# A change to a kernel

A Trainium2 kernel in raw Bass. Each change is traced through the code before it is run; then its result is given, and at the end why.

## The inputs

The reference program's inputs, by name, type and shape:

~~~text
x: float32 [32, 64, 512]
ctx_4096: float32 [32, 64, 512]
L0_xattn_Wq: float32 [64, 64]
L0_xattn_bq: float32 [64]
L0_xattn_Wk: float32 [64, 64]
L0_xattn_bk: float32 [64]
L0_xattn_Wv: float32 [64, 64]
L0_xattn_bv: float32 [64]
L0_xattn_Wo: float32 [64, 64]
L0_xattn_bo: float32 [64]
L0_ffn_W_gate: float32 [512, 8]
L0_ffn_b_gate: float32 [8]
L0_ffn_W_e: float32 [8, 512, 512]
L0_ffn_b_e: float32 [8, 512]
L1_xattn_Wq: float32 [512, 512]
L1_xattn_Wk: float32 [512, 128]
L1_xattn_Wv: float32 [512, 128]
L1_xattn_Wo: float32 [512, 512]
L1_ffn_w_gate: float32 [1376, 512]
L1_ffn_b_gate: float32 [1376]
L1_ffn_w_up: float32 [1376, 512]
L1_ffn_b_up: float32 [1376]
L1_ffn_w_down: float32 [512, 1376]
L1_ffn_b_down: float32 [512]
~~~

## The kernel

This version passes the check below. Parts that the changes do not touch are left out, as marked.

~~~python
import concourse.bass as bass
from concourse import mybir
from contextlib import ExitStack
F32 = mybir.dt.float32
F32R = mybir.dt.float32r
BF16 = mybir.dt.bfloat16
I32 = mybir.dt.int32
U32 = mybir.dt.uint32
ALU = mybir.AluOpType
ACT = mybir.ActivationFunctionType
AX = mybir.AxisListType
P = 128
BATCH, SEQ, DIM = 32, 64, 512
TILES = BATCH * SEQ // P
KD = DIM // P
# ... lines 16 to 19 left out
EXPERTS = 8
EW = KD * DIM
REGION = BATCH * SEQ + P
BLOCKS = 2 * TILES + EXPERTS - 1
KVH, GROUP, HD = 8, 4, 16
# ... lines 25 to 27 left out
TG = 4
def after(eng, *counts, tick):
    for n, (sem, value) in enumerate(counts):
        if not isinstance(value, int):
            eng.wait_ge(sem, value)
            if n == len(counts) - 1 or eng.engine == mybir.EngineType.SP:
                eng.sem_inc(tick, 1)
        elif value > 0:
            eng.wait_ge(sem, value)
def slot_full(t, par):
    return 16 * (t // 2 + 1) if isinstance(t, int) else t * 8 + (16 - 8 * par)
def upto(t, tiles):
    return min(t, tiles) if isinstance(t, int) else t
def pipelined(eng, tiles, stages):
    last_lag = max(lag for _, lag in stages)
    first = last_lag + 2 + last_lag % 2
    until = first + (tiles - first) // 2 * 2
    def peeled(s):
        for stage, lag in stages:
            if 0 <= s - lag < tiles:
                stage(s - lag, (s - lag) % 2)
    for s in range(first):
        peeled(s)
    with eng.Fori(first // 2, until // 2) as i:
        for odd in range(2):
            for stage, lag in stages:
                stage(2 * i + (odd - lag), (odd - lag) % 2)
    for s in range(until, tiles + last_lag):
        peeled(s)
class Ctx:
# ... lines 58 to 60 left out
    def sb(self, name, shape, dt=F32):
        return self.stack.enter_context(self.nc.sbuf_tensor(self.prefix + name, shape, dt))
    def pb(self, name):
        return self.stack.enter_context(self.nc.psum_tensor(self.prefix + name, [P, 512], F32))
# ... lines 65 to 72 left out
                first = 0
                for n in range(1, len(numbers) + 1):
                    if n == len(numbers) or numbers[n] != numbers[n - 1] + 1:
                        pool.sem_clear(range(numbers[first], numbers[n - 1] + 1))
                        first = n
def block_diagonal(ap):
    return ap[0:64, 0:64], ap[64:128, 64:128]
def layer0_phase(nc, shared, a):
    with ExitStack() as stack:
        c = Ctx(nc, stack, "a_")
        sb, pb, sem = c.sb, c.pb, c.sem
        wq, wk, wv, wo = (sb(n, [P, P]) for n in ("wq", "wk", "wv", "wo"))
        bq, bk = sb("bq", [P, 2, 64]), sb("bk", [P, 2, 64])
        bv, bo = sb("bv", [P, 1]), sb("bo", [P, 1])
        wg, bg = sb("wg", [P, KD, EXPERTS]), sb("bg", [P, EXPERTS])
        ident = sb("ident", [P, P])
        ctx_in, x_in, x_res, xn, xn2 = (sb(n, [P, 2, DIM]) for n in ("ctx_in", "x_in", "x_res", "xn", "xn2"))
        qT, kT, score, probT, attn, xT = (sb(n, [P, 2, DIM]) for n in ("qT", "kT", "score", "probT", "attn", "xT"))
        minus_half = sb("minus_half", [P, 1])
        v = sb("v", [P, 2, H0, LH + 1])
        wstage = sb("wstage", [P, 2, 1024])
        stats, mv, rstd = sb("stats", [P, 2, 6]), sb("mv", [P, 2, 2]), sb("rstd", [P, 2, 2])
# ... lines 95 to 107 stand in the diff
        counts, nblk, start, end = sb("counts", [P, 8]), sb("nblk", [P, 8]), sb("start", [P, 8]), sb("end", [P, 8])
        over, lower = sb("over", [P, 8, 16]), sb("lower", [P, 8, 8])
        blk, passed, bstart = sb("blk", [P, BLOCKS]), sb("passed", [P, BLOCKS, 8]), sb("bstart", [P, BLOCKS])
        bexp, table = sb("bexp", [P, BLOCKS]), sb("table", [P, 2, BLOCKS])
        padf, padi, shift = sb("padf", [P, 8]), sb("padi", [P, 8], I32), sb("shift", [P, 8])
# ... lines 113 to 119 stand in the diff
        ctx_loaded = [sem(f"ctx_loaded{i}") for i in range(2)]
        x_loaded = [sem(f"x_loaded{i}") for i in range(2)]
        res_loaded = [sem(f"res_loaded{i}") for i in range(2)]
        w_loaded = [sem(f"w_loaded{i}") for i in range(2)]
        x1_stored = [sem(f"x1_stored{i}") for i in range(2)]
        scattered = [sem(f"scattered{i}") for i in range(2)]
        w_hi, w_lo = sem("w_hi"), sem("w_lo")
        k_made, k_kept, q_made, q_kept = sem("k_made"), sem("k_kept"), sem("q_made"), sem("q_kept")
        v_made, v_kept, s_made, s_shifted, exp_done = sem("v_made"), sem("v_kept"), sem("s_made"), sem("s_shifted"), sem("exp_done")
        pt_made, pt_kept, o_made, o_kept = sem("pt_made"), sem("pt_kept"), sem("o_made"), sem("o_kept")
        y_made, x1_ready, xn_ready, xn2_ready = sem("y_made"), sem("x1_ready"), sem("xn_ready"), sem("xn2_ready")
        xt_made, xt_kept, l_made, both_ready = sem("xt_made"), sem("xt_kept"), sem("l_made"), sem("both_ready")
        r_made, at_ready, count_made, pad_ready, padded = sem("r_made"), sem("at_ready"), sem("count_made"), sem("pad_ready"), sem("padded")
        norm_step, norm2_step, max_step, sum_step = sem("norm_step"), sem("norm2_step"), sem("max_step"), sem("sum_step")
        mv_ready, mv2_ready, rs_step, rs2_step, rs_ready, rs2_ready = (sem(n) for n in ("mv_ready", "mv2_ready", "rs_step", "rs2_step", "rs_ready", "rs2_ready"))
        choose_step, place_step, table_step = sem("choose_step"), sem("place_step"), sem("table_step")
        sp_tick, act_tick, pool_tick, pe_tick, dve_tick = (sem(e + "_tick") for e in ("sp", "act", "pool", "pe", "dve"))
        stack.callback(c.clear)
        block = stack.enter_context(nc.Block())
        x_v = a["x"].rearrange("(t b) s d -> t (b s) d", b=2)
        c_v = a["ctx"].rearrange("(t b) s d -> t (b s) d", b=2)
        w_v = a["W_e"].rearrange("e (k p) h -> p (e k) h", p=P)
        loaded_consts = [0]
        @block.sync
        def _(sp):
# ... lines 145 to 148 left out
            for buf, w in ((wk, "Wk"), (wv, "Wv"), (wq, "Wq"), (wo, "Wo")):
                for part in block_diagonal(buf):
                    const(part, a[w])
            for buf, b in ((bk, "bk"), (bq, "bq")):
                for half in range(2):
                    const(buf[:, half, :], a[b].partition_broadcast(P))
            for buf, b in ((bv, "bv"), (bo, "bo")):
                for half in range(2):
                    const(buf[64 * half:64 * half + 64, :], a[b].rearrange("(p a) -> p a", a=1))
            const(bg[:, :], a["b_gate"].partition_broadcast(P))
            const(wg[:, :, :], a["W_gate"].rearrange("(k p) e -> p k e", p=P))
            def load_ctx(t, p):
                after(sp, (v_made, t - 1), tick=sp_tick)
                sp.dma_start(ctx_in[:, p, :], c_v[t, :, :]).then_inc(ctx_loaded[p], 16)
            def load_x(t, p):
                after(sp, (xn_ready, t - 1), tick=sp_tick)
                sp.dma_start(x_in[:, p, :], x_v[t, :, :]).then_inc(x_loaded[p], 16)
            def load_weights(t, p):
                after(sp, (w_lo, t - 1), tick=sp_tick)
                sp.dma_start(wstage[:, p, :].rearrange("p (k h) -> p k h", k=2), w_v[:, bass.ds(2 * t, 2), :]).then_inc(w_loaded[p], 16)
            def load_residual(t, p):
                after(sp, (xn2_ready, t - 1), (x1_stored[p], slot_full(t, p) - 16), tick=sp_tick)
                sp.dma_start(x_res[:, p, :], x_v[t, :, :]).then_inc(res_loaded[p], 16)
# ... lines 172 to 178 stand in the diff
                sp.dma_start(shared["xs"][bass.ds(row, P), :], zero_rows[:, :]).then_inc(padded, 16)
            sp.wait_ge(padded, 16 * EXPERTS)
            for i in range(2):
                sp.wait_ge(x1_stored[i], 8 * TILES)
        @block.gpsimd
        def _(pool):
            for buf in (wk, wv, wq, wo):
                pool.memset(buf[:, :], 0.0).then_inc(zeroed, 1)
            pool.memset(v[:, :, :, LH:LH + 1], 1.0).then_inc(made_const, 1)
            pool.memset(zero_rows[:, :], 0.0).then_inc(made_const, 1)
# ... lines 189 to 195 stand in the diff
            pool.memset(minus_half[:, :], -0.5).then_inc(made_const, 1)
            pool.memset(ident[:, :], 0.0).then_inc(ident0, 1)
            pool.memset(before[:, :], 1.0).then_inc(ident0, 1)
            pool.memset(below[:, :, :], 1.0).then_inc(ident0, 1)
            pool.wait_ge(ident0, 3)
            pool.affine_select(out=ident[:, :], in_=ident[:, :], compare_op=ALU.not_equal, fill=1.0,
                               base=0, pattern=[[-1, P]], channel_multiplier=1).then_inc(made_const, 1)
            pool.affine_select(out=before[:, :], in_=before[:, :], compare_op=ALU.is_ge, fill=0.0,
                               base=-1, pattern=[[1, P]], channel_multiplier=-1).then_inc(made_const, 1)
            pool.affine_select(out=below[:, :, :], in_=below[:, :, :], compare_op=ALU.is_ge, fill=0.0,
                               base=-1, pattern=[[1, 8], [-1, 8]], channel_multiplier=0).then_inc(made_const, 1)
            def inverse_deviation(t, m, r, step, done):
                pool.tensor_scalar(m[:, 1:2], m[:, 1:2], EPS, None, ALU.add).then_inc(step, 1)
                after(pool, (step, 2 * t + 1), tick=pool_tick)
                pool.tensor_tensor(r[:, 0:1], m[:, 1:2], minus_half[:, :], ALU.pow).then_inc(step, 1)
                after(pool, (step, 2 * t + 2), tick=pool_tick)
                pool.tensor_scalar(r[:, 1:2], m[:, 0:1], -1.0, r[:, 0:1], ALU.mult, ALU.mult).then_inc(done, 1)
            def scale_x(t, p):
                after(pool, (mv_ready, t + 1), (xn_ready, t - 1), tick=pool_tick)
                inverse_deviation(t, mv[:, p, :], rstd[:, p, :], rs_step, rs_ready)
            def scale_x1(t, p):
                after(pool, (mv2_ready, t + 1), (xn2_ready, t - 1), tick=pool_tick)
                inverse_deviation(t, mv2[:, p, :], rstd2[:, p, :], rs2_step, rs2_ready)
            def low_part(t, p):
                after(pool, (w_hi, t + 1), tick=pool_tick)
                dst = bass.ds(1024 * t, 1024)
                pool.tensor_tensor(shared["w_lo"][:, dst], wstage[:, p, :], shared["w_hi"][:, dst].bitcast(F32), ALU.subtract).then_inc(w_lo, 1)
            def scatter(t, p):
                after(pool, (at_ready, t + 1), tick=pool_tick)
# ... lines 225 to 231 stand in the diff
        def _(act):
            act.wait_ge(consts_loaded, loaded_consts[0])
            act.wait_ge(made_const, N_CONST)
            def keep_v(t, p):
                after(act, (v_made, t + 1), (o_made, t - 1), tick=act_tick)
                act.activation(v[:, p, :, 0:LH], pv[:, :].rearrange("p (h l) -> p h l", h=H0), ACT.Identity, bias=bv[:, 0:1]).then_inc(v_kept, 1)
            def norm_x(t, p):
                after(act, (rs_ready, t + 1), (q_made, t - 1), tick=act_tick)
                act.activation(xn[:, p, :], x_in[:, p, :], ACT.Identity, scale=rstd[:, p, 0:1], bias=rstd[:, p, 1:2]).then_inc(xn_ready, 1)
            def norm_x1(t, p):
                after(act, (rs2_ready, t + 1), (xt_made, t - 1), (scattered[p], 2 * slot_full(t, p) - 32), tick=act_tick)
                act.activation(xn2[:, p, :], x_res[:, p, :], ACT.Identity, scale=rstd2[:, p, 0:1], bias=rstd2[:, p, 1:2]).then_inc(xn2_ready, 1)
            def exponent(t, p):
                after(act, (s_shifted, t + 1), tick=act_tick)
                act.activation(score[:, p, :], score[:, p, :], ACT.Exp, scale=SCALE0).then_inc(exp_done, 1)
            def keep_probT(t, p):
                after(act, (pt_made, t + 1), (o_made, t - 1), tick=act_tick)
                act.activation(probT[:, p, :], pt[:, :], ACT.Copy).then_inc(pt_kept, 1)
            def keep_xT(t, p):
                after(act, (xt_made, t + 1), (l_made, t - 1), tick=act_tick)
                act.activation(xT[:, p, :], pt[:, :], ACT.Copy).then_inc(xt_kept, 1)
# ... lines 253 to 278 stand in the diff
                            rows, cols = slice(64 * r, 64 * r + 64), slice(P * j + 64 * b, P * j + 64 * b + 64)
                            mm = pe.matmul(ps[rows, cols], qT[rows, p, cols], kT[rows, p, cols], start=True, stop=True)
                mm.then_inc(s_made, 1)
            def transpose_probs(t, p):
                after(pe, (exp_done, t + 1), (xt_kept, t - 1), tick=pe_tick)
                for j in range(4):
                    mm = pe.transpose(pt[:, P * j:P * j + P], score[:, p, P * j:P * j + P], ident[:, :])
                mm.then_inc(pt_made, 1)
            def make_attn(t, p):
                after(pe, (pt_kept, t + 1), (v_kept, t + 1), (o_kept, t), tick=pe_tick)
                for h in range(H0):
                    for b in range(2):
                        rows = slice(64 * b, 64 * b + 64)
                        mm = pe.matmul(po[rows, h // 4, 65 * (h % 4):65 * (h % 4) + 65], probT[rows, p, 64 * h:64 * h + 64],
# ... lines 293 to 299 stand in the diff
                for j in range(4):
                    mm = pe.transpose(pt[:, P * j:P * j + P], xn2[:, p, P * j:P * j + P], ident[:, :])
                mm.then_inc(xt_made, 1)
# ... lines 303 to 389 stand in the diff
                ins.then_inc(table_step, 1)
                dve.wait_ge(table_step, steps[0])
            def spread(ap, rows):
                return ap.rearrange("p (x e) -> p x e", x=1).to_broadcast([P, rows, 8])
# ... lines 394 to 400 stand in the diff
            then(dve.tensor_reduce(nblk[:, :], over[:, :, :], AX.X, ALU.add))
            then(dve.tensor_tensor(lower[:, :, :], below[:, :, :], spread(nblk[:, :], 8), ALU.mult))
            then(dve.tensor_reduce(start[:, :], lower[:, :, :], AX.X, ALU.add))
            then(dve.tensor_tensor(end[:, :], start[:, :], nblk[:, :], ALU.add))
            then(dve.tensor_scalar(shared["last"][:, :], end[:, 7:8], -1.0, None, ALU.add))
            then(dve.tensor_scalar(blk[:, :], blk[:, :], shared["last"][:, 0:1], None, ALU.min))
            then(dve.tensor_tensor(passed[:, :, :], each(blk[:, :], 8), spread(end[:, :], BLOCKS), ALU.is_ge))
            then(dve.tensor_reduce(bexp[:, :], passed[:, :, :], AX.X, ALU.add))
            then(dve.tensor_tensor(passed[:, :, :], passed[:, :, :], spread(nblk[:, :], BLOCKS), ALU.mult))
            then(dve.tensor_reduce(bstart[:, :], passed[:, :, :], AX.X, ALU.add))
            then(dve.tensor_tensor(bstart[:, :], blk[:, :], bstart[:, :], ALU.subtract))
            then(dve.tensor_scalar(bstart[:, :], bstart[:, :], float(P), None, ALU.mult))
            then(dve.scalar_tensor_tensor(table[:, 0, :], bexp[:, :], float(REGION), bstart[:, :], ALU.mult, ALU.add))
            then(dve.tensor_scalar(table[:, 1, :], bexp[:, :], float(DIM), None, ALU.mult))
            then(dve.tensor_copy(shared["table"][:, :, :], table[:, :, :]))
            then(dve.scalar_tensor_tensor(shift[:, :], start[:, :], float(P), region_at[:, :], ALU.mult, ALU.subtract))
            then(dve.tensor_tensor(moved[:, :, :], hot_kept[:, :, :, :].rearrange("p t k e -> p (t k) e"), spread(shift[:, :], 2 * TILES), ALU.mult))
            then(dve.tensor_reduce(at_kept2[:, :], moved[:, :, :], AX.X, ALU.add))
            then(dve.tensor_tensor(at_kept2[:, :], at_kept2[:, :], at_kept[:, :, :].rearrange("p t k -> p (t k)"), ALU.add))
            then(dve.tensor_copy(shared["y_at"][:, :], at_kept2[:, :]))
def identity(pool, buf, zeroed, made):
    pool.memset(buf[:, :], 0.0).then_inc(zeroed, 1)
    pool.wait_ge(zeroed, 1)
    pool.affine_select(out=buf[:, :], in_=buf[:, :], compare_op=ALU.not_equal, fill=1.0,
                       base=0, pattern=[[-1, P]], channel_multiplier=1).then_inc(made, 1)
def expert_phase(nc, shared, b_e):
    with ExitStack() as stack:
        c = Ctx(nc, stack, "b_")
        sb, pb, sem = c.sb, c.pb, c.sem
        bias, ident = sb("bias", [P, EXPERTS * DIM]), sb("ident", [P, P])
        rows, biased, result = sb("rows", [P, 2, DIM]), sb("biased", [P, 2, DIM]), sb("result", [P, 2, DIM])
        rowsT_hi, rowsT_lo = sb("rowsT_hi", [P, 2, DIM], F32R), sb("rowsT_lo", [P, 2, DIM], F32R)
        pt, py = [pb(f"pt{i}") for i in range(2)], [pb(f"py{i}") for i in range(2)]
# ... lines 434 to 437 left out
        sp_tick, act_tick, pe_tick, dve_tick = (sem(e + "_tick") for e in ("sp", "act", "pe", "dve"))
# ... lines 439 to 443 left out
        def _(sp):
            def load(b, p):
                row = sp.value_load(table[0:1, 0, bass.ds(b, 1)], min_val=0, max_val=EXPERTS * REGION - P)
                after(sp, (t_made, b - 1), tick=sp_tick)
                sp.dma_start(rows[:, p, :], shared["xs"][bass.ds(row, P), :]).then_inc(rows_loaded[p], 16)
# ... lines 449 to 460 left out
        def _(pe):
            pe.wait_ge(ident_made, 1)
            def transpose_rows(b, p):
                after(pe, (rows_loaded[p], slot_full(b, p)), (lo_kept, b - 1), tick=pe_tick)
                for k in range(KD):
                    mm = pe.transpose(pt[p][:, P * k:P * k + P], rows[:, p, P * k:P * k + P], ident[:, :])
                mm.then_inc(t_made, 1)
            def multiply(b, p):
                at = pe.value_load(table[0:1, 1, bass.ds(b, 1)], min_val=0, max_val=(EXPERTS - 1) * DIM)
                after(pe, (hi_kept, b + 1), (lo_kept, b + 1), (biased_made, b - 1), tick=pe_tick)
                for k in range(KD):
# ... lines 472 to 475 left out
                    mm = pe.matmul(py[p][:, :], lo, w_hi[:, cols], start=False, stop=k == KD - 1)
                mm.then_inc(y_made, 1)
            pipelined(pe, BLOCKS, [(transpose_rows, 0), (multiply, 1)])
        @block.scalar
        def _(act):
            def keep_high(b, p):
                after(act, (t_made, b + 1), (y_made, b - 1), tick=act_tick)
                act.activation(rowsT_hi[:, p, :], pt[p][:, :], ACT.Copy).then_inc(hi_kept, 1)
# ... lines 484 to 488 left out
        def _(dve):
            dve.wait_ge(bias_loaded, 16)
            def keep_low(b, p):
                after(dve, (hi_kept, b + 1), (y_made, b - 1), tick=dve_tick)
                dve.tensor_tensor(rowsT_lo[:, p, :], pt[p][:, :], rowsT_hi[:, p, :].bitcast(F32), ALU.subtract).then_inc(lo_kept, 1)
            def add_bias(b, p):
                at = dve.value_load(table[0:1, 1, bass.ds(b, 1)], min_val=0, max_val=(EXPERTS - 1) * DIM)
                after(dve, (y_made, b + 1), (result_made, b - 1), tick=dve_tick)
                dve.tensor_tensor(biased[:, p, :], py[p][:, :], bias[:, bass.ds(at, DIM)], ALU.add).then_inc(biased_made, 1)
            pipelined(dve, BLOCKS, [(keep_low, 0), (add_bias, 1)])
GUC = 2 * KD * INTER // TILES
def layer1_phase(nc, shared, a):
    with ExitStack() as stack:
        c = Ctx(nc, stack, "c_")
        sb, pb, sem = c.sb, c.pb, c.sem
        proj_hi, proj_lo = sb("proj_hi", [P, 2, KD * DIM], F32R), sb("proj_lo", [P, 2, KD * DIM], F32R)
        wk, wv = sb("wk", [P, KD, P]), sb("wv", [P, KD, P])
        ident, minus_half, own_head = sb("ident", [P, P]), sb("minus_half", [P, 1]), sb("own_head", [P, KVH])
        stage = sb("stage", [P, 2, 1024])
        x_in, x_out, xn, qT, attn, ctxT = (sb(n, [P, 2, DIM]) for n in ("x_in", "x_out", "xn", "qT", "attn", "ctxT"))
        y_in, y_at = sb("y_in", [P, 2, 2, DIM]), sb("y_at", [P, 2, 2], I32)
        xT_hi, xT_lo, aT_hi, aT_lo = (sb(n, [P, 2, DIM], F32R) for n in ("xT_hi", "xT_lo", "aT_hi", "aT_lo"))
        kT, keys, values = sb("kT", [P, 2, P]), sb("keys", [P, 2, 2, DIM]), sb("values", [P, 2, 2, 4, 2, HD + 1])
        score, probT = sb("score", [P, 2, DIM]), sb("probT", [P, 2, DIM])
        smax, rsum = sb("smax", [P, 2, KVH]), sb("rsum", [P, 2, 2, KVH, 1])
        stats, mv, rstd = sb("stats", [P, 2, 6]), sb("mv", [P, 2, 2]), sb("rstd", [P, 2, 2])
        n_out, stats3, mv3, rstd3 = sb("n_out", [P, 2, DIM]), sb("stats3", [P, 2, 6]), sb("mv3", [P, 2, 2]), sb("rstd3", [P, 2, 2])
        ps, pt, po = ([pb(f"{n}{i}") for i in range(2)] for n in ("ps", "pt", "po"))
# ... lines 517 to 527 left out
        x1_loaded, ctx_loaded, y_loaded, gu_loaded, x2_stored, x2_loaded, x3_stored = (
            [sem(f"{n}{i}") for i in range(2)] for n in ("x1_loaded", "ctx_loaded", "y_loaded", "gu_loaded", "x2_stored", "x2_loaded", "x3_stored"))
        sp_tick, act_tick, pool_tick, pe_tick, dve_tick = (sem(e + "_tick") for e in ("sp", "act", "pool", "pe", "dve"))
# ... lines 531 to 536 left out
        def _(sp):
            for n in range(4):
# ... lines 539 to 542 left out
                if n == 1:
                    sp.dma_start(wk[:, :, :], a["Wk"].rearrange("(k p) n -> p k n", p=P)).then_inc(weights_loaded, 16)
                    sp.dma_start(wv[:, :, :], a["Wv"].rearrange("(k p) n -> p k n", p=P)).then_inc(weights_loaded, 16)
            def load_x1(t, p):
                after(sp, (xn_ready, t - 1), (x2_stored[p], slot_full(t, p) - 16), tick=sp_tick)
                sp.dma_start(x_in[:, p, :], shared["x1"][t, :, :]).then_inc(x1_loaded[p], 16)
            def load_ctx(t, p):
                after(sp, (kv_made, t - 1), tick=sp_tick)
                sp.dma_start(ctxT[:, p, :], a["ctxT"][t, :, :]).then_inc(ctx_loaded[p], 16)
# ... lines 552 to 556 left out
            def store_x2(t, p):
                after(sp, (x2_ready, t + 1), tick=sp_tick)
                sp.dma_start(shared["x2"][t, :, :], x_in[:, p, :]).then_inc(x2_stored[p], 16)
# ... lines 560 to 569 left out
            for i in range(2):
                sp.wait_ge(n_stored[i], 8 * TILES)
                sp.wait_ge(x3_stored[i], 8 * TILES)
        @block.gpsimd
        def _(pool):
# ... lines 575 to 583 left out
            pool.affine_select(out=ident[:, :], in_=ident[:, :], compare_op=ALU.not_equal, fill=1.0,
                               base=0, pattern=[[-1, P]], channel_multiplier=1).then_inc(const_made, 1)
            pool.affine_select(out=own_head[:, :], in_=own_head[:, :], compare_op=ALU.is_ge, fill=0.0,
                               base=0, pattern=[[-HD, KVH]], channel_multiplier=1).then_inc(zeroed, 1)
            pool.wait_ge(zeroed, 4)
            pool.affine_select(out=own_head[:, :], in_=own_head[:, :], compare_op=ALU.is_ge, fill=0.0,
                               base=HD - 1, pattern=[[HD, KVH]], channel_multiplier=-1).then_inc(const_made, 1)
# ... lines 591 to 598 left out
            def add_first(t, p):
                after(pool, (x1_loaded[p], slot_full(t, p)), (y_loaded[p], 2 * slot_full(t, p)), tick=pool_tick)
                pool.tensor_tensor(x_in[:, p, :], x_in[:, p, :], y_in[:, p, 0, :], ALU.add).then_inc(x2_added, 1)
            def inverse_deviation(t, m, r, step, done):
                pool.tensor_scalar(m[:, 1:2], m[:, 1:2], EPS, None, ALU.add).then_inc(step, 1)
                after(pool, (step, 2 * t + 1), tick=pool_tick)
                pool.tensor_tensor(r[:, 0:1], m[:, 1:2], minus_half[:, :], ALU.pow).then_inc(step, 1)
                after(pool, (step, 2 * t + 2), tick=pool_tick)
                pool.tensor_scalar(r[:, 1:2], m[:, 0:1], -1.0, r[:, 0:1], ALU.mult, ALU.mult).then_inc(done, 1)
# ... lines 608 to 613 left out
            def spread_keys(t, p):
                after(pool, (kt_kept, t + 1), (s_made, 4 * t - 4), tick=pool_tick)
                for b in range(2):
                    pool.tensor_tensor(keys[:, p, b, :].rearrange("p (h e) -> p h e", h=KVH),
                                       kT[:, p, 64 * b:64 * b + 64].rearrange("p (x e) -> p x e", x=1).to_broadcast([P, KVH, 64]),
                                       own_head[:, :].rearrange("p (h x) -> p h x", x=1).to_broadcast([P, KVH, 64]), ALU.mult).then_inc(keys_ready, 1)
            def low_part(t, p):
                after(pool, (gu_hi, t + 1), tick=pool_tick)
                dst = bass.ds(GUC * t, GUC)
                pool.tensor_tensor(shared["gu_lo"][:, dst], stage[:, p, 0:GUC], shared["gu_hi"][:, dst].bitcast(F32), ALU.subtract).then_inc(gu_lo, 1)
            pipelined(pool, TILES, [(gather, 0), (add_first, 1), (low_part, 2), (scale_x2, 1), (scale_x3, 4), (spread_keys, 2)])
        @block.scalar
        def _(act):
# ... lines 627 to 629 left out
            def keep_kT(t, p):
                after(act, (kv_made, t + 1), (keys_ready, 2 * t - 2), tick=act_tick)
                act.activation(kT[:, p, :], pg[:, 0:P], ACT.Copy).then_inc(kt_kept, 1)
            def norm_x(t, p):
                after(act, (rs_ready, t + 1), (xt_made, t - 1), tick=act_tick)
                act.activation(xn[:, p, :], x_in[:, p, :], ACT.Identity, scale=rstd[:, p, 0:1], bias=rstd[:, p, 1:2]).then_inc(xn_ready, 1)
# ... lines 636 to 641 left out
            def keep_q(t, p):
                after(act, (q_made, t + 1), (s_made, 4 * t - 4), tick=act_tick)
                act.activation(qT[:, p, :].rearrange("p (b g q) -> p g b q", b=2, g=GROUP),
                               ph[:, :].rearrange("p (g b q) -> p g b q", g=GROUP, b=2), ACT.Copy).then_inc(q_kept, 1)
            def exponent(i):
                def stage_(t, p):
                    after(act, (s_shifted, 4 * t + i + 1), tick=act_tick)
                    act.activation(score[:, i % 2, :], score[:, i % 2, :], ACT.Exp, scale=SCALE1).then_inc(exp_done, 1)
                return stage_
            def keep_probT(i):
                def stage_(t, p):
                    after(act, (pt_made, 4 * t + i + 1), (o_made, 4 * t + i - 1), tick=act_tick)
                    act.activation(probT[:, i % 2, :], pt[i % 2][:, :], ACT.Copy).then_inc(pt_kept, 1)
# ... lines 655 to 659 left out
            def high_part(t, p):
# ... lines 661 to 666 left out
        def _(pe):
# ... lines 668 to 670 left out
            def transpose_x(t, p):
                after(pe, (xn_ready, t + 1), (kt_kept, t + 1), (v_kept, 4 * t + 4), tick=pe_tick)
                for k in range(KD):
                    mm = pe.transpose(pg[:, P * k:P * k + P], xn[:, p, P * k:P * k + P], ident[:, :])
                mm.then_inc(xt_made, 1)
            def make_q(t, p):
                after(pe, (xhi_kept, t + 1), (xlo_kept, t + 1), (x3_ready, t - 1), tick=pe_tick)
                for g in range(GROUP):
                    out = ph[:, P * g:P * g + P]
                    for k in range(KD):
# ... lines 681 to 683 left out
                        mm = pe.matmul(out, proj_lo[:, 0, cols], xT_hi[:, p, xs], start=False, stop=k == KD - 1)
                mm.then_inc(q_made, 1)
            def make_kv(t, p):
                after(pe, (ctx_loaded[p], slot_full(t, p)), (alo_kept, t - 1), tick=pe_tick)
                rows = ctxT[:, p, :].rearrange("p (k n) -> p k n", k=KD)
                for k in range(KD):
                    pe.matmul(pg[:, 0:P], wk[:, k, :], rows[:, k, :], start=k == 0, stop=k == KD - 1)
                for k in range(KD):
                    mm = pe.matmul(pg[:, P:2 * P], rows[:, k, :], wv[:, k, :], start=k == 0, stop=k == KD - 1)
                mm.then_inc(kv_made, 1)
            def scores(i):
                def stage_(t, p):
                    after(pe, (q_kept, t + 1), (keys_ready, 2 * t + 2), (s_shifted, 4 * t + i - 1), tick=pe_tick)
                    pe.matmul(ps[i % 2][:, :], qT[:, p, P * i:P * i + P], keys[:, p, i // 2, :], start=True, stop=True).then_inc(s_made, 1)
                return stage_
            def transpose_probs(i):
                def stage_(t, p):
                    after(pe, (exp_done, 4 * t + i + 1), (pt_kept, 4 * t + i - 1), tick=pe_tick)
                    for j in range(4):
                        mm = pe.transpose(pt[i % 2][:, P * j:P * j + P], score[:, i % 2, P * j:P * j + P], ident[:, :])
                    mm.then_inc(pt_made, 1)
                return stage_
            def attend(i):
                def stage_(t, p):
                    b = i // 2
                    after(pe, (pt_kept, 4 * t + i + 1), (o_kept, 2 * t + b - 1), tick=pe_tick)
                    for j in range(4):
                        at = 136 * (i % 2) + 34 * j
                        mm = pe.matmul(po[b][:, at:at + 34], probT[:, i % 2, P * j:P * j + P],
                                       values[:, p, b, j, :, :].rearrange("p r d -> p (r d)"), start=True, stop=True)
                    mm.then_inc(o_made, 1)
                return stage_
            def transpose_attn(t, p):
                after(pe, (o_kept, 2 * t + 2), (xlo_kept, upto(t + 2, TILES)), tick=pe_tick)
                for i in range(4):
                    mm = pe.transpose(pg[:, P * i:P * i + P], attn[:, p, P * i:P * i + P], ident[:, :])
                mm.then_inc(at_made, 1)
            def project(t, p):
# ... lines 722 to 728 left out
                mm.then_inc(w_made, 1)
# ... lines 730 to 733 left out
        def _(dve):
            dve.wait_ge(const_made, N_CONST)
            for n in range(4):
                dve.wait_ge(proj_hi_made, n + 1)
                cols = slice(1024 * (n % 2), 1024 * (n % 2) + 1024)
                dve.tensor_tensor(proj_lo[:, n // 2, cols], stage[:, n % 2, :], proj_hi[:, n // 2, cols].bitcast(F32), ALU.subtract).then_inc(proj_lo_made, 1)
            def add_second(t, p):
                after(dve, (x2_added, t + 1), (rs_ready, t - 1), tick=dve_tick)
                dve.tensor_tensor(x_in[:, p, :], x_in[:, p, :], y_in[:, p, 1, :], ALU.add).then_inc(x2_ready, 1)
                after(dve, (x2_ready, t + 1), tick=dve_tick)
                dve.bn_stats(stats[:, p, :], x_in[:, p, :]).then_inc(stat_step, 1)
                after(dve, (stat_step, t + 1), tick=dve_tick)
                dve.bn_aggr(mv[:, p, :], stats[:, p, :]).then_inc(mv_ready, 1)
            def keep_low_x(t, p):
                after(dve, (xhi_kept, t + 1), (q_made, t - 1), tick=dve_tick)
                dve.tensor_tensor(xT_lo[:, p, :], pg[:, :], xT_hi[:, p, :].bitcast(F32), ALU.subtract).then_inc(xlo_kept, 1)
# ... lines 750 to 755 left out
            def shift_scores(i):
                def stage_(t, p):
# ... lines 758 to 760 left out
                    dve.tensor_reduce(smax[:, i % 2, :], rows, AX.X, ALU.max).then_inc(max_step, 1)
                    after(dve, (max_step, n + 1), (pt_made, n - 1), tick=dve_tick)
                    peak = smax[:, i % 2, :].rearrange("p (h x) -> p h x", x=1).to_broadcast([P, KVH, 64])
                    dve.tensor_tensor(score[:, i % 2, :].rearrange("p (h e) -> p h e", h=KVH), rows, peak, ALU.subtract).then_inc(s_shifted, 1)
                return stage_
            def keep_attn(b):
                def stage_(t, p):
# ... lines 768 to 770 left out
                    dve.reciprocal(rsum[:, b, :, :, :], heads[:, :, :, HD:HD + 1]).then_inc(sum_step, 1)
                    after(dve, (sum_step, n + 1), (at_made, t - 1), tick=dve_tick)
                    dve.tensor_tensor(attn[:, p, 256 * b:256 * b + 256].rearrange("p (c h d) -> p c h d", c=2, h=KVH), heads[:, :, :, 0:HD],
                                      rsum[:, b, :, :, :].to_broadcast([P, 2, KVH, HD]), ALU.mult).then_inc(o_kept, 1)
                return stage_
            def keep_low_attn(t, p):
                after(dve, (ahi_kept, t + 1), (w_made, t - 1), tick=dve_tick)
                order = "p (g b q) -> p b g q"
                dve.tensor_tensor(aT_lo[:, p, :].rearrange(order, g=GROUP, b=2), pg[:, :].rearrange("p (b g q) -> p b g q", b=2, g=GROUP),
                                  aT_hi[:, p, :].bitcast(F32).rearrange(order, g=GROUP, b=2), ALU.subtract).then_inc(alo_kept, 1)
# ... lines 781 to 789 left out
def ffn_phase(nc, shared, a, out):
    TOK, GROUPS, LAST = TG * P, TILES // TG, NI - 1
    with ExitStack() as stack:
        c = Ctx(nc, stack, "d_")
        sb, pb, sem = c.sb, c.pb, c.sem
# ... lines 795 to 797 left out
        stage, n_in, x_res = sb("stage", [P, 2, DIM]), sb("n_in", [P, TG, DIM]), sb("x_res", [P, TG, DIM])
# ... lines 799 to 810 left out
        sp_tick, act_tick, pool_tick, pe_tick, dve_tick = (sem(e + "_tick") for e in ("sp", "act", "pool", "pe", "dve"))
# ... lines 812 to 990 left out
def build(nc, a, out, phases=4):
    with ExitStack() as stack:
        def sb(name, shape, dt=F32):
            return stack.enter_context(nc.sbuf_tensor(name, shape, dt))
# ... lines 995 to 1003 left out
        with ExitStack() as moe:
            shared["w_hi"] = moe.enter_context(nc.sbuf_tensor("expert_w_hi", [P, EXPERTS * EW], F32R))
# ... lines 1006 to 1031 left out
    both = np.stack([a.pop("L1_ffn_w_gate"), a.pop("L1_ffn_w_up")])
# ... lines 1033 to 1049 left out
~~~

## The check

Each version is built for the chip and then run in the instruction-level simulator with its race detector on. The run must end, and the outputs must be finite and agree with the reference within bounds. A version can fail by a data race, a semaphore race, a deadlock, NaN or inf, wrong values, a read of memory that it has not written, or a refusal by the build. The simulator fills memory that was never written with NaN and refuses most reads of bytes that still belong to an earlier tile.

## Change 1, to the kernel above

~~~diff
--- before.py
+++ after.py
@@ -95,13 +95,13 @@
         stats2, mv2, rstd2 = sb("stats2", [P, 2, 6]), sb("mv2", [P, 2, 2]), sb("rstd2", [P, 2, 2])
         smax = sb("smax", [P, 2, 8])
         rsum = sb("rsum", [P, 2, 2, 4, 1])
-        logit, peak8, turn = sb("logit", [P, 2, 8]), sb("peak8", [P, 2, 2]), sb("turn", [P, 2, 8])
+        logit, top8, chosen = sb("logit", [P, 2, 8]), sb("top8", [P, 2, 8]), sb("chosen", [P, 2, 8], U32)
         both, rank = sb("both", [P, 2, 8], BF16), sb("rank", [P, 2, 8])
         picked = sb("picked", [P, 2, 2, 8])
         ati = sb("ati", [P, 2, 2], I32)
         seen = sb("seen", [P, 8])
         seenb = sb("seenb", [P, 8], BF16)
-        from_last, region_at = sb("from_last", [P, 8]), sb("region_at", [P, 8])
+        expert_no, region_at = sb("expert_no", [P, 8]), sb("region_at", [P, 8])
         before, ones = sb("before", [P, P], BF16), sb("ones", [P, P], BF16)
         zero_rows = sb("zero_rows", [P, DIM])
         k128, below = sb("k128", [P, 8, 16]), sb("below", [P, 8, 8])
@@ -113,7 +113,7 @@
         at_kept2 = sb("at_kept2", [P, 2 * TILES])
         moved = sb("moved", [P, TILES * 2, 8])
         at_kept, hot_kept = sb("at_kept", [P, TILES, 2]), sb("hot_kept", [P, TILES, 2, 8])
-        pk, pq, pv, ps, pt, py = (pb(n) for n in ("pk", "pq", "pv", "ps", "pt", "py"))
+        pkq, pv, ps, pt, py, pr = (pb(n) for n in ("pkq", "pv", "ps", "pt", "py", "pr"))
         po = stack.enter_context(nc.psum_tensor("a_po", [P, 2, 512], F32))
         N_CONST = 13
         consts_loaded, zeroed, ident0, made_const = sem("consts_loaded"), sem("zeroed"), sem("ident0"), sem("made_const")
@@ -172,7 +172,7 @@
             def store_x1(t, p):
                 after(sp, (x1_ready, t + 1), tick=sp_tick)
                 sp.dma_start(shared["x1"][t, :, :], x_res[:, p, :]).then_inc(x1_stored[p], 16)
-            pipelined(sp, TILES, [(load_x, 0), (load_ctx, 1), (load_weights, 1), (store_x1, 5), (load_residual, 3)])
+            pipelined(sp, TILES, [(load_x, 0), (load_ctx, 0), (load_weights, 1), (store_x1, 5), (load_residual, 3)])
             sp.wait_ge(pad_ready, 1)
             for e in range(EXPERTS):
                 row = sp.value_load(padi[0:1, e:e + 1], min_val=0, max_val=EXPERTS * REGION - P)
@@ -189,7 +189,7 @@
             pool.memset(ones[:, :], 1.0).then_inc(made_const, 1)
             pool.memset(seenb[:, :], 0.0).then_inc(made_const, 1)
             pool.memset(seen[:, :], 0.0).then_inc(made_const, 1)
-            for buf, pattern, base in ((from_last, [[-1, 8]], 8), (region_at, [[REGION, 8]], 0),
+            for buf, pattern, base in ((expert_no, [[1, 8]], 0), (region_at, [[REGION, 8]], 0),
                                        (k128, [[0, 8], [P, 16]], 0), (blk, [[1, BLOCKS]], 0)):
                 pool.iota(buf[:], pattern, base=base, channel_multiplier=0,
                           allow_small_or_imprecise_dtypes=True).then_inc(made_const, 1)
@@ -225,7 +225,7 @@
                 for k in range(2):
                     pool.indirect_dma_start(out=shared["xs"], out_offset=bass.IndirectOffsetOnAxis(ap=ati[:, p, k:k + 1], axis=0),
                                             in_=xn2[:, p, :], in_offset=None).then_inc(scattered[p], 16)
-            pipelined(pool, TILES, [(scale_x, 0), (scale_x1, 3), (scatter, 4), (low_part, 2)])
+            pipelined(pool, TILES, [(scatter, 5), (scale_x1, 3), (scale_x, 0), (low_part, 2)])
             for i in range(2):
                 pool.wait_ge(scattered[i], 16 * TILES)
         @block.scalar
@@ -253,26 +253,26 @@
             def high_part(t, p):
                 after(act, (w_loaded[p], slot_full(t, p)), tick=act_tick)
                 act.activation(shared["w_hi"][:, bass.ds(1024 * t, 1024)], wstage[:, p, :], ACT.Copy).then_inc(w_hi, 1)
-            pipelined(act, TILES, [(keep_v, 1), (keep_probT, 2), (norm_x1, 3), (exponent, 1), (norm_x, 0), (keep_xT, 3), (high_part, 1)])
+            pipelined(act, TILES, [(keep_xT, 4), (keep_probT, 2), (keep_v, 1), (high_part, 1), (norm_x1, 3), (exponent, 1), (norm_x, 0)])
         @block.tensor
         def _(pe):
             pe.wait_ge(consts_loaded, loaded_consts[0])
             pe.wait_ge(made_const, N_CONST)
             def make_k(t, p):
-                after(pe, (ctx_loaded[p], slot_full(t, p)), (k_kept, t), tick=pe_tick)
+                after(pe, (ctx_loaded[p], slot_full(t, p)), (q_kept, t), tick=pe_tick)
                 for j in range(4):
-                    mm = pe.matmul(pk[:, P * j:P * j + P], ctx_in[:, p, P * j:P * j + P], wk[:, :], start=True, stop=True)
+                    mm = pe.matmul(pkq[:, P * j:P * j + P], ctx_in[:, p, P * j:P * j + P], wk[:, :], start=True, stop=True)
                 mm.then_inc(k_made, 1)
             def make_v(t, p):
                 after(pe, (v_kept, t), tick=pe_tick)
                 pe.matmul(pv[:, :], wv[:, :], ctx_in[:, p, :], start=True, stop=True).then_inc(v_made, 1)
             def make_q(t, p):
-                after(pe, (xn_ready, t + 1), (q_kept, t), tick=pe_tick)
+                after(pe, (xn_ready, t + 1), (k_kept, t + 1), tick=pe_tick)
                 for j in range(4):
-                    mm = pe.matmul(pq[:, P * j:P * j + P], xn[:, p, P * j:P * j + P], wq[:, :], start=True, stop=True)
+                    mm = pe.matmul(pkq[:, P * j:P * j + P], xn[:, p, P * j:P * j + P], wq[:, :], start=True, stop=True)
                 mm.then_inc(q_made, 1)
             def make_scores(t, p):
-                after(pe, (q_kept, t + 1), (k_kept, t + 1), (s_shifted, t), tick=pe_tick)
+                after(pe, (q_kept, t + 1), (s_shifted, t), tick=pe_tick)
                 for j in range(4):
                     for b in range(2):
                         for r in range(2):
@@ -293,7 +293,7 @@
                                        v[rows, p, h, :], start=True, stop=True)
                 mm.then_inc(o_made, 1)
             def project(t, p):
-                after(pe, (o_kept, t + 1), (both_ready, t), tick=pe_tick)
+                after(pe, (o_kept, t + 1), (x1_ready, t), tick=pe_tick)
                 pe.matmul(py[:, :], wo[:, :], attn[:, p, :], start=True, stop=True).then_inc(y_made, 1)
             def transpose_x(t, p):
                 after(pe, (xn2_ready, t + 1), (pt_kept, upto(t + 2, TILES)), tick=pe_tick)
@@ -303,87 +303,93 @@
             def make_logits(t, p):
                 after(pe, (xt_kept, t + 1), (at_ready, t), tick=pe_tick)
                 for j in range(4):
-                    mm = pe.matmul(py[:, 0:8], xT[:, p, P * j:P * j + P], wg[:, j, :], start=j == 0, stop=j == 3)
+                    mm = pe.matmul(pr[:, 0:8], xT[:, p, P * j:P * j + P], wg[:, j, :], start=j == 0, stop=j == 3)
                 mm.then_inc(l_made, 1)
             def make_rank(t, p):
-                after(pe, (both_ready, t + 1), (at_ready, t), (x1_ready, upto(t + 2, TILES)), tick=pe_tick)
-                pe.matmul(py[:, 0:8], before[:, :], both[:, p, :], start=True, stop=False)
-                pe.matmul(py[:, 0:8], ones[:, :], seenb[:, :], start=False, stop=True).then_inc(r_made, 1)
-            pipelined(pe, TILES, [(make_k, 1), (make_v, 1), (make_q, 1), (project, 3), (transpose_probs, 2),
-                                  (make_scores, 1), (make_rank, 4), (transpose_x, 3), (make_attn, 2), (make_logits, 3)])
+                after(pe, (both_ready, t + 1), (at_ready, t), tick=pe_tick)
+                pe.matmul(pr[:, 0:8], before[:, :], both[:, p, :], start=True, stop=False)
+                pe.matmul(pr[:, 0:8], ones[:, :], seenb[:, :], start=False, stop=True).then_inc(r_made, 1)
+            pipelined(pe, TILES, [(transpose_x, 4), (make_q, 1), (project, 3), (make_rank, 5), (make_logits, 4), (transpose_probs, 2), (make_v, 1),
+                                  (make_scores, 1), (make_attn, 2), (make_k, 0)])
             pe.wait_ge(at_ready, TILES)
-            pe.matmul(py[:, 0:8], ones[:, :], seenb[:, :], start=True, stop=True).then_inc(count_made, 1)
+            pe.matmul(pr[:, 0:8], ones[:, :], seenb[:, :], start=True, stop=True).then_inc(count_made, 1)
         @block.vector
         def _(dve):
             dve.wait_ge(consts_loaded, loaded_consts[0])
             dve.wait_ge(made_const, N_CONST)
-            def statistics(t, x, st, m, step, done):
-                dve.bn_stats(st, x).then_inc(step, 1)
-                after(dve, (step, t + 1), tick=dve_tick)
-                dve.bn_aggr(m, st).then_inc(done, 1)
-            def norm_x(t, p):
-                after(dve, (x_loaded[p], slot_full(t, p)), (rs_ready, t - 1), tick=dve_tick)
-                statistics(t, x_in[:, p, :], stats[:, p, :], mv[:, p, :], norm_step, mv_ready)
+            def sum_x(t, p):
+                after(dve, (x_loaded[p], slot_full(t, p)), tick=dve_tick)
+                dve.bn_stats(stats[:, p, :], x_in[:, p, :]).then_inc(norm_step, 1)
+            def average_x(t, p):
+                after(dve, (norm_step, t + 1), (rs_ready, t - 1), tick=dve_tick)
+                dve.bn_aggr(mv[:, p, :], stats[:, p, :]).then_inc(mv_ready, 1)
             def by_chunk(ap):
                 return ap.rearrange("p (j o) -> p j o", j=4)
             def keep_k(t, p):
                 after(dve, (k_made, t + 1), (s_made, t - 1), tick=dve_tick)
-                dve.tensor_tensor(by_chunk(kT[:, p, :]), by_chunk(pk[:, :]), bk4, ALU.add).then_inc(k_kept, 1)
+                dve.tensor_tensor(by_chunk(kT[:, p, :]), by_chunk(pkq[:, :]), bk4, ALU.add).then_inc(k_kept, 1)
             def keep_q(t, p):
                 after(dve, (q_made, t + 1), (s_made, t - 1), tick=dve_tick)
-                dve.tensor_tensor(by_chunk(qT[:, p, :]), by_chunk(pq[:, :]), bq4, ALU.add).then_inc(q_kept, 1)
+                dve.tensor_tensor(by_chunk(qT[:, p, :]), by_chunk(pkq[:, :]), bq4, ALU.add).then_inc(q_kept, 1)
             bk4, bq4 = (b[:, :, :].rearrange("p (x a) o -> p x (a o)", x=1).to_broadcast([P, 4, P]) for b in (bk, bq))
+            def max_scores(t, p):
+                after(dve, (s_made, t + 1), tick=dve_tick)
+                dve.tensor_reduce(smax[:, p, :], ps[:, :].rearrange("p (g e) -> p g e", g=8), AX.X, ALU.max).then_inc(max_step, 1)
             def shift_scores(t, p):
-                after(dve, (s_made, t + 1), tick=dve_tick)
-                rows = ps[:, :].rearrange("p (g e) -> p g e", g=8)
-                dve.tensor_reduce(smax[:, p, :], rows, AX.X, ALU.max).then_inc(max_step, 1)
                 after(dve, (pt_made, t - 1), (max_step, t + 1), tick=dve_tick)
                 peak = smax[:, p, :].rearrange("p (g x) -> p g x", x=1).to_broadcast([P, 8, 64])
-                dve.tensor_tensor(score[:, p, :].rearrange("p (g e) -> p g e", g=8), rows, peak, ALU.subtract).then_inc(s_shifted, 1)
+                dve.tensor_tensor(score[:, p, :].rearrange("p (g e) -> p g e", g=8), ps[:, :].rearrange("p (g e) -> p g e", g=8), peak, ALU.subtract).then_inc(s_shifted, 1)
+            def heads():
+                return po[:, :, 0:260].rearrange("p b (h l) -> p b h l", h=4)
+            def invert_sums(t, p):
+                after(dve, (o_made, t + 1), tick=dve_tick)
+                dve.reciprocal(rsum[:, p, :, :], heads()[:, :, :, 64:65]).then_inc(sum_step, 1)
             def keep_attn(t, p):
-                after(dve, (o_made, t + 1), tick=dve_tick)
-                heads = po[:, :, 0:260].rearrange("p b (h l) -> p b h l", h=4)
-                dve.reciprocal(rsum[:, p, :, :], heads[:, :, :, 64:65]).then_inc(sum_step, 1)
                 after(dve, (y_made, t - 1), (sum_step, t + 1), tick=dve_tick)
-                dve.tensor_tensor(attn[:, p, :].rearrange("p (b h l) -> p b h l", b=2, h=4), heads[:, :, :, 0:64],
+                dve.tensor_tensor(attn[:, p, :].rearrange("p (b h l) -> p b h l", b=2, h=4), heads()[:, :, :, 0:64],
                                   rsum[:, p, :, :].to_broadcast([P, 2, 4, 64]), ALU.mult).then_inc(o_kept, 1)
             def add_residual(t, p):
                 after(dve, (y_made, t + 1), (res_loaded[p], slot_full(t, p)), tick=dve_tick)
                 dve.scalar_tensor_tensor(x_res[:, p, :], py[:, :], bo[:, 0:1], x_res[:, p, :], ALU.add, ALU.add).then_inc(x1_ready, 1)
-                after(dve, (x1_ready, t + 1), (rs2_ready, t - 1), tick=dve_tick)
-                statistics(t, x_res[:, p, :], stats2[:, p, :], mv2[:, p, :], norm2_step, mv2_ready)
-            def choose(t, p):
+            def sum_x1(t, p):
+                after(dve, (x1_ready, t + 1), tick=dve_tick)
+                dve.bn_stats(stats2[:, p, :], x_res[:, p, :]).then_inc(norm2_step, 1)
+            def average_x1(t, p):
+                after(dve, (norm2_step, t + 1), (rs2_ready, t - 1), tick=dve_tick)
+                dve.bn_aggr(mv2[:, p, :], stats2[:, p, :]).then_inc(mv2_ready, 1)
+            def add_gate_bias(t, p):
                 after(dve, (l_made, t + 1), tick=dve_tick)
-                base = t * CHOOSE_STEPS
-                dve.tensor_tensor(logit[:, p, :], py[:, 0:8], bg[:, :], ALU.add).then_inc(choose_step, 1)
-                for k in range(2):
-                    after(dve, (choose_step, base + 5 * k + 1), tick=dve_tick)
-                    dve.tensor_reduce(peak8[:, p, 0:1], logit[:, p, :], AX.X, ALU.max).then_inc(choose_step, 1)
-                    after(dve, (choose_step, base + 5 * k + 2), tick=dve_tick)
-                    dve.scalar_tensor_tensor(turn[:, p, :], logit[:, p, :], peak8[:, p, 0:1], from_last[:, :], ALU.is_ge, ALU.mult).then_inc(choose_step, 1)
-                    after(dve, (choose_step, base + 5 * k + 3), tick=dve_tick)
-                    dve.tensor_reduce(peak8[:, p, 1:2], turn[:, p, :], AX.X, ALU.max).then_inc(choose_step, 1)
-                    after(dve, (choose_step, base + 5 * k + 4), tick=dve_tick)
-                    dve.tensor_scalar(hot_kept[:, t, k, :], from_last[:, :], peak8[:, p, 1:2], None, ALU.is_equal).then_inc(choose_step, 1)
-                    after(dve, (choose_step, base + 5 * k + 5), tick=dve_tick)
-                    if k == 0:
-                        dve.scalar_tensor_tensor(logit[:, p, :], hot_kept[:, t, 0, :], -3.0e38, logit[:, p, :], ALU.mult, ALU.add).then_inc(choose_step, 1)
+                dve.tensor_tensor(logit[:, p, :], pr[:, 0:8], bg[:, :], ALU.add).then_inc(choose_step, 1)
+            def sort_logits(t, p):
+                after(dve, (choose_step, 4 * t + 1), tick=dve_tick)
+                dve.max(top8[:, p, :], logit[:, p, :]).then_inc(choose_step, 1)
+            def find_experts(t, p):
+                after(dve, (choose_step, 4 * t + 2), tick=dve_tick)
+                dve.max_index(chosen[:, p, :], top8[:, p, :], logit[:, p, :]).then_inc(choose_step, 1)
+            def mark_experts(t, p):
+                after(dve, (choose_step, 4 * t + 3), tick=dve_tick)
+                dve.tensor_tensor(hot_kept[:, t, :, :], chosen[:, p, 0:2].rearrange("p (k x) -> p k x", x=1).to_broadcast([P, 2, 8]),
+                                  expert_no[:, :].rearrange("p (x e) -> p x e", x=1).to_broadcast([P, 2, 8]), ALU.is_equal).then_inc(choose_step, 1)
+            def add_marks(t, p):
+                after(dve, (choose_step, 4 * t + 4), (r_made, t), tick=dve_tick)
                 dve.tensor_tensor(both[:, p, :], hot_kept[:, t, 0, :], hot_kept[:, t, 1, :], ALU.add).then_inc(both_ready, 1)
-            def place(t, p):
+            def add_region(t, p):
                 after(dve, (r_made, t + 1), tick=dve_tick)
-                base = t * PLACE_STEPS
-                dve.tensor_tensor(rank[:, p, :], py[:, 0:8], region_at[:, :], ALU.add).then_inc(place_step, 1)
+                dve.tensor_tensor(rank[:, p, :], pr[:, 0:8], region_at[:, :], ALU.add).then_inc(place_step, 1)
                 dve.tensor_tensor(seen[:, :], seen[:, :], both[:, p, :], ALU.add).then_inc(place_step, 1)
-                after(dve, (place_step, base + 2), tick=dve_tick)
+            def pick_ranks(t, p):
+                after(dve, (place_step, 5 * t + 2), tick=dve_tick)
                 dve.tensor_copy(seenb[:, :], seen[:, :]).then_inc(place_step, 1)
                 dve.tensor_tensor(picked[:, p, :, :], hot_kept[:, t, :, :], rank[:, p, :].rearrange("p (x e) -> p x e", x=1).to_broadcast([P, 2, 8]), ALU.mult).then_inc(place_step, 1)
-                after(dve, (place_step, base + 4), tick=dve_tick)
+            def sum_ranks(t, p):
+                after(dve, (place_step, 5 * t + 4), tick=dve_tick)
                 dve.tensor_reduce(at_kept[:, t, :], picked[:, p, :, :], AX.X, ALU.add).then_inc(place_step, 1)
-                after(dve, (place_step, base + 5), (scattered[p], 2 * slot_full(t, p) - 32), tick=dve_tick)
+            def round_ranks(t, p):
+                after(dve, (place_step, 5 * t + 5), (scattered[p], 2 * slot_full(t, p) - 32), tick=dve_tick)
                 dve.tensor_copy(ati[:, p, :], at_kept[:, t, :]).then_inc(at_ready, 1)
-            CHOOSE_STEPS, PLACE_STEPS = 10, 5
-            pipelined(dve, TILES, [(keep_k, 1), (keep_q, 1), (choose, 4), (add_residual, 3), (norm_x, 0),
-                                   (shift_scores, 1), (place, 4), (keep_attn, 2)])
+            pipelined(dve, TILES, [(keep_q, 1), (add_region, 5), (add_residual, 3), (pick_ranks, 5), (sum_x1, 3), (add_gate_bias, 4),
+                                   (average_x1, 3), (sum_ranks, 5), (sum_x, 0), (sort_logits, 4), (average_x, 0), (round_ranks, 5), (max_scores, 1),
+                                   (find_experts, 4), (shift_scores, 1), (mark_experts, 4), (invert_sums, 2), (add_marks, 4), (keep_attn, 2), (keep_k, 0)])
             steps = [0]
             def then(ins):
                 steps[0] += 1
@@ -394,7 +400,7 @@
             def each(ap, n):
                 return ap.rearrange("p (e x) -> p e x", x=1).to_broadcast([P, ap.shape[1], n])
             dve.wait_ge(count_made, 1)
-            then(dve.tensor_copy(counts[:, :], py[:, 0:8]))
+            then(dve.tensor_copy(counts[:, :], pr[:, 0:8]))
             then(dve.tensor_tensor(padf[:, :], counts[:, :], region_at[:, :], ALU.add))
             dve.tensor_copy(padi[:, :], padf[:, :]).then_inc(pad_ready, 1)
             then(dve.tensor_tensor(over[:, :, :], each(counts[:, :], 16), k128[:, :, :], ALU.is_gt))
~~~

### Trace

1. The hunks, in order.
 - SBUF names: `peak8`, `turn`, `from_last` go. `top8` [P,2,8], `chosen` [P,2,8] U32 and `expert_no` [P,8] come.
 - PSUM: `pk` and `pq` merge into `pkq`; `pr` is new.
 - SP: `load_ctx` lag 1 becomes 0.
 - Pool iota: `expert_no` gets pattern [1,8], base 0.
 - Pool list: scatter moves to lag 5 and first place.
 - ACT list: reordered, `keep_xT` lag 3 becomes 4.
 - PE: `make_k` waits `q_kept, t`; `make_q` waits `k_kept, t + 1`; `project` waits `x1_ready, t`; logits, rank and count move to `pr`; list reordered, rank at lag 5, logits at 4, `make_k` at 0.
 - DVE: statistics, softmax, choose and place are split into small stages; max and max_index replace the peak loop; new list.
 - The tail copy reads `pr`.

2. PSUM space. `pkq, pv, ps, pt, py, pr` are six [P,512] F32 tensors, one 2 KiB bank each, and `a_po` [P,2,512] is two. The total is 8 banks, exactly what PSUM has. SBUF: `top8` and `chosen` add 128 bytes per partition, `peak8` and `turn` give back 80. The growth is small.

3. New operands. `dve.max(top8[:, p, :], logit[:, p, :])` takes 8 values and gives 8. `max_index` writes `chosen` as U32. `mark_experts` compares U32 `chosen[:, p, 0:2]` with F32 `expert_no`. The Trainium skill says VectorE computes in FP32 with integers converted, exact below 2^24, so indices 0 to 7 are exact. `expert_no` is filled by Pool iota, counted in `made_const`, and DVE waits for 13. The iota tuple still has four entries, so `N_CONST` is not moved by it.

4. `pkq` sharing. Does `make_q(t)` overwrite keys not yet read? It waits `k_kept, t + 1`, posted by `keep_k(t)`. `make_k(t+1)` waits `q_kept, t + 1`, posted by `keep_q(t)`. The bank alternates K, Q, K, Q. For issue order: PE step 0 ends with make_k(0); DVE step 0 ends with keep_k(0); PE step 1 has make_q(0) early and make_k(1) last; DVE step 1 starts with keep_q(0) and ends with keep_k(1), which waits `s_made, 0`. This closes with no cycle.

5. Loop bounds. On SP, Pool, PE and DVE `last_lag` is 5, so `first` = 5 + 2 + 1 = 8, `until` = 8 + 8 = 16, and Fori runs 4 to 8. A lag-5 stage at s = 8 has t = 3, parity (0-5)%2 = 1, which agrees. The final peeled steps on these four engines are 16 to 20. `upto(t + 2, TILES)` inside the loop is at most 11 + 2 = 13, so the missing clamp there does no harm.

6. Transposes through `pt`. `transpose_x(t)` at step t+4 waits `pt_kept` t+2, that is keep_probT(t+1), on ACT at step t+3. `transpose_probs(t)` at step t+2 waits `xt_kept, t - 1`, which is keep_xT(t-2), first on ACT in step t+2. transpose_x(t-2) is first on PE in the same step. No cycle here.

7. Scatter against `xn2`. `norm_x1(t)` at step t+3 waits for scatter(t-2), placed first in Pool step t+3, ahead of `scale_x1(t)`. Scatter(t-2) needs `at_ready` t-1 from round_ranks(t-2), DVE step t+3. `average_x1(t)`, which scale_x1(t) needs, waits only `rs2_ready, t - 1` besides its own sum. This route is free of a cycle in itself.

8. `py`. project(t) overwrites `py` after `x1_ready` reaches t, posted by add_residual(t-1), its only remaining reader. That access is ordered.

9. `pr` data order. make_logits(t) waits `at_ready, t`, so add_region(t-1) has read the previous rank. make_rank(t) waits `both_ready, t + 1`, behind add_gate_bias(t) through `choose_step`. Counts per tile: gate bias, sort, find, mark give 4, as in `4 * t + 4`; place posts 2 + 2 + 1 = 5, as in `5 * t + 5`. The bytes are ordered.

10. `pr` liveness. Can those waits all be met in the order in which DVE and PE issue? For t = 0, make_logits(0) has `at_ready, 0`, which issues no wait. On DVE step 4, add_gate_bias(0), sort, find, mark and add_marks(0) run. PE step 5 holds make_rank(0), which waits `both_ready` 1, met, and posts `r_made` 1.
 Next on PE is make_logits(1): `after(pe, (xt_kept, t + 1), (at_ready, t), tick=pe_tick)` waits for `at_ready` ≥ 1.
 DVE step 5 issues keep_q(4), add_region(0), add_residual(2), pick_ranks(0), sum_x1(2), add_gate_bias(1), average_x1(2), sum_ranks(0), and further on round_ranks(0).
 add_gate_bias(1) does `after(dve, (l_made, t + 1), tick=dve_tick)`, so DVE waits for `l_made` ≥ 2, and only make_logits(1) brings it there.
 make_logits(1) needs `at_ready` 1, and its only poster is `dve.tensor_copy(ati[:, p, :], at_kept[:, t, :]).then_inc(at_ready, 1)` in round_ranks(0), six places behind add_gate_bias(1) in the same DVE step.
 DVE waits on PE, and PE waits on a DVE instruction behind the one that blocks.

11. Could the order be escaped? A `wait_ge` sits on the DVE's own stream, and the Trainium skill (PSUM page) calls the VectorE queue strict FIFO. PE matmuls also keep program order; only LDWEIGHTS is pulled ahead. `peeled` calls the stages in list order, and step 5 is below `first` = 8, so all values are plain integers. `after` skips only values of 0 or less, and here they are 1 and 2. The old list had choose(t) and place(t) both at lag 4, with choose(1) one whole step after place(0), so this cycle is new.

12. Is another fault met before step 5? sum_x(t) lost its `rs_ready` wait, yet it overwrites `stats[p]` after average_x(t-2): keep_q(t-1) earlier in that step has waited `q_made` t, which runs back through `xn_ready` and `rs_ready` to `mv_ready`. `smax` and `rsum` are rewritten two tiles later, behind `s_shifted` and `o_kept` chains. `ctx_in` is reloaded after `v_made` t-1, and make_k(t-2) precedes make_v(t-2) on PE. `both[p]` is first written in step 4, guarded by `r_made, t`. None of these stops the run or races sooner.

13. Weighing. The cycle of step 10 holds on every schedule: `l_made` 2 needs `at_ready` 1, which stands behind the wait for `l_made` 2. The layouts, operands and data order of the other places close. The forecast is that the kernel stops in the sixth step of the first phase, with DVE held at add_gate_bias(1) and PE at make_logits(1), and the others starved behind them.

Verdict before the run: it deadlocks (chance of passing: 3 in 100).

### Result

The version deadlocked.

~~~text
DeadlockException: Deadlock detected!
simulate(): machine quiescent with 22 timeline(s) still parked — deadlock:
  Core 0: PE waits for DVE, DVE waits for PE.
  The program has branches, so an instruction said to be still to come may never run.
  Core 0: PE is stuck at I-1160 (Matmult, kernel.py:306): a_at_ready (Sem140) is 0 and must be >= 1. DVE I-1857 (TensorCopy, kernel.py:389) would add 1, but comes 8 instructions after I-1843, where DVE is stuck; 9 more instructions would add to it.
  Core 0: DVE is stuck at I-1843 (TensorTensor, kernel.py:362): a_l_made (Sem137) is 1 and must be >= 2. PE I-1163 (Matmult, kernel.py:306) would add 1, but comes 3 instructions after I-1160, where PE is stuck; 8 more instructions would add to it.
  Core 0: ACT is stuck at I-751 (EventSemaphore, just before kernel.py:249): a_pt_made (Sem127) is 3 and must be >= 4. PE I-1169 (Matmult, kernel.py:285) would add 1, but comes 8 instructions after I-1160, where PE is stuck; 6 more instructions would add to it.
  Core 0: SP is stuck at I-109 (DMACopy, kernel.py:162):
~~~

## Trying a fix

Step 10 found this: PE I-1160, `a_at_ready` 0 of 1, is `make_logits(1)`; DVE I-1843, `a_l_made` 1 of 2, is `add_gate_bias(1)`. SP's line is cut. A repair must release `pr` when `add_region(t-1)` has read it: `place_step` 5(t-1)+2 = `5 * t - 3`.

~~~diff
--- before.py
+++ after.py
@@ -302,5 +302,5 @@
                 mm.then_inc(xt_made, 1)
             def make_logits(t, p):
-                after(pe, (xt_kept, t + 1), (at_ready, t), tick=pe_tick)
+                after(pe, (xt_kept, t + 1), (place_step, 5 * t - 3), tick=pe_tick)
                 for j in range(4):
                     mm = pe.matmul(pr[:, 0:8], xT[:, p, P * j:P * j + P], wg[:, j, :], start=j == 0, stop=j == 3)
~~~

`add_region(t-1)` stands before `add_gate_bias(t)` in the DVE list, and `make_rank(t-1)` before `make_logits(t)` on PE, so the cycle opens. The later `place_step` increments follow a DVE wait for the same count, so no semaphore race is expected. `make_rank` keeps `at_ready` for `seenb`. No space total moves. The remaining risk is values from the new selection code, or a race that the stop hid. Chance of passing: 88 in 100.

The patched version passed the check.

The run confirms that waiting for `place_step` at `5 * t - 3` opens the cycle, and that the new selection stages give values within bounds in the simulator; the patched version was not run on a chip. It cures the fault and gives up no part of the change. The count also takes in the update of `seen`, which does not touch `pr`, so the wait is one instruction longer than the bytes need. The try says that a repair must release `pr` at that count, which is too strict: placing `sum_ranks` and then `round_ranks` ahead of `add_gate_bias` in the DVE list would also open this cycle, at the price of part of the new order. That order was not run.

## Why change 1 failed

A blocked instruction holds everything behind it on its own in-order queue. So the instruction that posts a count must not stand behind one that waits, through another engine, for that count.

In the earlier kernel `make_logits` had the same `(at_ready, t)` wait, but `choose` and `place` were both at lag 4, so `place(0)` ran a whole step before `choose(1)`.

The waits cannot be met on a chip either: the Trainium skill's page on debugging hangs lists an unsatisfiable set of semaphore waits as a cause.

The trace in hindsight. The forecast was right, and step 10 decided it; step 11 rightly rules out an escape by reordering. The patched version keeps the merged `pkq` bank, the new list orders and the small DVE stages, so its run supports, for the simulator, what steps 4 to 9 and 12 concluded about them. It settles nothing about the chip. The trace named no second fault, and the run showed none.

To carry over. When a stage list splits a block into different lags, recheck each cross-engine wait that uses the block's last semaphore. Its poster must come ahead, on its in-order queue, of any instruction that waits for the guarded work.
